# A change to a kernel

A Trainium2 kernel in Tile for eight cores. Each change is traced through the code before it is run; then its result is given, and at the end why.

## The inputs

From the reference program:

~~~python
kernel_name = 'mk_prb_d2_jaxref_r4_662963'
~~~

The reference program's inputs, by name, type and shape, before any split over the cores:

~~~text
L0_attn_x: bfloat16 [8, 512, 256]
L0_attn_w_down_q: bfloat16 [128, 256]
L0_attn_w_down_kv: bfloat16 [128, 256]
L0_attn_w_up_q: bfloat16 [1024, 128]
L0_attn_w_up_k: bfloat16 [1024, 128]
L0_attn_w_up_v: bfloat16 [1024, 128]
L0_attn_w_out: bfloat16 [256, 1024]
L0_attn_ln_scale: bfloat16 [256]
L0_attn_ln_bias: bfloat16 [256]
L0_ffn_w1: bfloat16 [1024, 256]
L0_ffn_b1: bfloat16 [1024]
L0_ffn_w2: bfloat16 [256, 1024]
L0_ffn_b2: bfloat16 [256]
L1_attn_Wq: bfloat16 [256, 256]
L1_attn_Wk: bfloat16 [256, 256]
L1_attn_Wv: bfloat16 [256, 256]
L1_attn_Wo: bfloat16 [256, 256]
L1_ffn_Wg: bfloat16 [256, 8]
L1_ffn_bg: bfloat16 [8]
L1_ffn_W1: bfloat16 [8, 256, 1024]
L1_ffn_b1: bfloat16 [8, 1024]
L1_ffn_W2: bfloat16 [8, 1024, 256]
L1_ffn_b2: bfloat16 [8, 256]
~~~

## The kernel

This version passes the check below.

~~~python
import numpy as np
import concourse.bass as bass
from concourse import mybir
F32 = mybir.dt.float32
F32R = mybir.dt.float32r
BF = mybir.dt.bfloat16
FH = mybir.dt.float16
A = mybir.AluOpType
AF = mybir.ActivationFunctionType
AX = mybir.AxisListType.X
S, D, H, DH, NP = 512, 256, 16, 64, 8
EPS = 1e-5
def input_shard_spec():
    return {"L0_attn_x": (("core_a", "core_b", "hbm"), None, None)}
def _rope_tables():
    inv = 1.0 / 10000.0 ** (np.arange(0, 64, 2, dtype=np.float32) / 64)
    fr = np.outer(np.arange(S, dtype=np.float32), inv)
    cos = np.concatenate([np.cos(fr), np.cos(fr)], -1)[:, ::2].T
    sin = np.concatenate([np.sin(fr), np.sin(fr)], -1)[:, ::2].T
    ct = np.concatenate([cos] * 4, 0)
    st = np.concatenate([-sin, sin, -sin, sin], 0)
    return ct.astype(np.float32), st.astype(np.float32)
def kernel(tc, ins, outs):
    nc = tc.nc
    ACT, DVE, POOL, PE = nc.scalar, nc.vector, nc.gpsimd, nc.tensor
    ct_np, st_np = _rope_tables()
    rope_d = nc.inline_tensor(np.stack([ct_np, st_np], 1))
    ident_d = nc.inline_tensor(np.eye(128, dtype=np.float32))
    bdm = np.zeros((128, 4, 17), np.float32)
    for h in range(4):
        bdm[32 * h : 32 * h + 32, h] = 1
    tri = (np.arange(128)[:, None] <= np.arange(128)[None, :]).astype(np.float32)
    mask_d = nc.inline_tensor(np.concatenate([bdm.reshape(128, 68), tri], 1))
    pi = np.arange(128)
    ohm = np.zeros((128, 512), np.float32)
    ohm[:, 0:128] = pi[:, None] % 16 == pi[None, :] % 16
    ohm[:, 128:256] = pi[:, None] < pi[None, :]
    ohm[:, 256:320] = (pi[:, None] // 16 == (np.arange(64) % 8)[None, :])
    ohm[:, 320:352] = 512 * (np.arange(32) % 8)[None, :] + 1
    route_d = nc.inline_tensor(ohm)
    iota_d = nc.inline_tensor(np.broadcast_to(np.arange(512, dtype=np.float16), (128, 512)).copy())
    from contextlib import ExitStack
    with ExitStack() as es:
        cp = es.enter_context(tc.sbuf_pool(name="const", bufs=1))
        l0_es = es.enter_context(ExitStack())
        lp = l0_es.enter_context(tc.sbuf_pool(name="l0", bufs=1))
        early_es = l0_es.enter_context(ExitStack())
        ep = early_es.enter_context(tc.sbuf_pool(name="early", bufs=1))
        ps2 = es.enter_context(tc.psum_pool(name="ps2", bufs=2))
        ps1 = es.enter_context(tc.psum_pool(name="ps1", bufs=2))
        psS = es.enter_context(tc.psum_pool(name="psS", bufs=2))
        def P2(name="p2"):
            return ps2.tile([128, 2, 512], F32, name="p2")
        def P1(shape=None, dt=F32):
            return ps1.tile(shape or [128, 512], dt, name="p1")
        alt = [0]
        def PA(shape=None, dt=F32):
            alt[0] ^= 1
            return P1(shape, dt) if alt[0] else PS(shape, dt)
        def PS(shape=None, dt=F32):
            return psS.tile(shape or [128, 512], dt, name="s")
        def sb(shape, dt, name):
            return cp.tile(shape, dt, name=name)
        def l0(shape, dt, name, **kw):
            return lp.tile(shape, dt, name=name, **kw)
        def el(shape, dt, name):
            return ep.tile(shape, dt, name=name)
        flip = [0]
        def evac(out, in_, eng=None):
            if eng is None:
                flip[0] ^= 1
                eng = "v" if flip[0] else "s"
            if eng == "v":
                DVE.tensor_copy(out, in_)
            else:
                ACT.copy(out, in_)
        xb = el([128, 4, D], BF, "xb")
        nc.sync.dma_start(out=xb[:], in_=ins["L0_attn_x"][0].rearrange("(t p) d -> p t d", p=128))
        identf = sb([128, 128], F32, "identf")
        nc.scalar.dma_start(out=identf[:], in_=ident_d[:, :])
        wdn = el([128, 2, D], BF, "wdn")
        nc.scalar.dma_start(out=wdn[:, 0, :], in_=ins["L0_attn_w_down_q"][:, :])
        nc.scalar.dma_start(out=wdn[:, 1, :], in_=ins["L0_attn_w_down_kv"][:, :])
        vec = el([128, 128], BF, "vec")
        nc.scalar.dma_start(out=vec[0:64, :], in_=ins["L1_ffn_b1"][:, :].rearrange("e (f p) -> (e f) p", p=128))
        nc.scalar.dma_start(out=vec[64:72, :], in_=ins["L0_ffn_b1"][:].rearrange("(f p) -> f p", p=128))
        nc.scalar.dma_start(out=vec[72:74, :], in_=ins["L0_attn_ln_scale"][:].rearrange("(f p) -> f p", p=128))
        nc.scalar.dma_start(out=vec[74:76, :], in_=ins["L0_attn_ln_bias"][:].rearrange("(f p) -> f p", p=128))
        wup = []
        for nm in ("q", "k", "v"):
            t = el([128, 8, 128], BF, "wup" + nm)
            nc.sync.dma_start(out=t[:], in_=ins["L0_attn_w_up_" + nm][:, :].rearrange("(a p) c -> p a c", p=128))
            wup.append(t)
        rope = l0([128, 2, S], F32, "rope")
        nc.sync.dma_start(out=rope[:], in_=rope_d[:, :, :])
        w1 = el([128, 8, D], BF, "w1")
        nc.sync.dma_start(out=w1[:], in_=ins["L0_ffn_w1"][:, :].rearrange("(a p) d -> p a d", p=128))
        w2 = el([128, 2, 1024], BF, "w2")
        nc.sync.dma_start(out=w2[:], in_=ins["L0_ffn_w2"][:, :].rearrange("(a p) d -> p a d", p=128))
        wout = el([128, 2, 1024], BF, "wout")
        nc.sync.dma_start(out=wout[:], in_=ins["L0_attn_w_out"][:, :].rearrange("(a p) d -> p a d", p=128))
        b2row = sb([1, D], BF, "b2row")
        nc.sync.dma_start(out=b2row[:], in_=ins["L0_ffn_b2"][:].rearrange("(o d) -> o d", o=1))
        wl1 = sb([128, 4, 2, D], BF, "wl1")
        for i, nm in enumerate(("Wq", "Wk", "Wv", "Wo")):
            nc.sync.dma_start(out=wl1[:, i], in_=ins["L1_attn_" + nm][:, :].rearrange("(a p) d -> p a d", p=128))
        wg = sb([128, 2, 8], BF, "wg")
        nc.sync.dma_start(out=wg[:], in_=ins["L1_ffn_Wg"][:, :].rearrange("(a p) e -> p a e", p=128))
        bgr = sb([1, 8], BF, "bgr")
        nc.sync.dma_start(out=bgr[:], in_=ins["L1_ffn_bg"][:].rearrange("(o d) -> o d", o=1))
        b2e = sb([8, D], BF, "b2e")
        nc.sync.dma_start(out=b2e[:], in_=ins["L1_ffn_b2"][:, :])
        masks = sb([128, 196], F32, "masks")
        nc.sync.dma_start(out=masks[:], in_=mask_d[:, :])
        route = sb([128, 512], F32, "route")
        nc.sync.dma_start(out=route[:], in_=route_d[:, :])
        iota = sb([128, 512], FH, "iota")
        nc.sync.dma_start(out=iota[:], in_=iota_d[:, :])
        W1 = sb([128, 8, 2, 1024], BF, "W1")
        W2 = sb([128, 8, 8, D], BF, "W2")
        for e in range(8):
            nc.sync.dma_start(out=W1[:, e], in_=ins["L1_ffn_W1"][e].rearrange("(a p) f -> p a f", p=128))
            nc.sync.dma_start(out=W2[:, e], in_=ins["L1_ffn_W2"][e].rearrange("(a p) d -> p a d", p=128))
        identb = sb([128, 128], BF, "identb")
        ACT.copy(identb[:], identf[:])
        identh = sb([128, 128], FH, "identh")
        POOL.tensor_copy(identh[:], identf[:])
        onesb = sb([1, 128], BF, "onesb")
        POOL.memset(onesb[:], 1.0)
        onesf = sb([1, 128], F32, "onesf")
        POOL.memset(onesf[:], 1.0)
        vaug = l0([128, 4, H, 65], BF, "vaug")
        POOL.memset(vaug[:, :, :, 64:65], 1.0)
        mhalf = sb([128, 4], F32, "mhalf")
        POOL.memset(mhalf[:], -0.5)
        st6 = sb([128, 4, 6], F32, "st6")
        mv = sb([128, 4, 2], F32, "mv")
        for t in range(4):
            DVE.bn_stats(st6[:, t], xb[:, t])
            DVE.bn_aggr(mv[:, t], st6[:, t])
        ve = sb([128, 4], F32, "ve")
        r1 = sb([128, 4], F32, "r1")
        r2 = sb([128, 4], F32, "r2")
        DVE.tensor_scalar(ve[:], mv[:, :, 1], EPS, None, op0=A.add)
        POOL.tensor_tensor(r1[:], ve[:], mhalf[:], op=A.pow)
        DVE.tensor_tensor(r2[:], r1[:], r1[:], op=A.mult)
        DVE.tensor_tensor(r2[:], r2[:], mv[:, :, 1], op=A.mult)
        DVE.tensor_scalar(r2[:], r2[:], EPS, None, op0=A.add)
        POOL.tensor_tensor(r2[:], r2[:], mhalf[:], op=A.pow)
        xn = el([128, 4, D], F32, "xn")
        xnh = el([128, 4, D], FH, "xnh")
        xh = el([128, 4, D], F32, "xh")
        xr = sb([128, 4, D], F32, "xr")
        for t in range(4):
            DVE.tensor_scalar(xn[:, t], xb[:, t], mv[:, t, 0:1], r1[:, t : t + 1], op0=A.subtract, op1=A.mult)
            DVE.tensor_scalar(xh[:, t], xn[:, t], r2[:, t : t + 1], None, op0=A.mult)
        vecp = PA([128, 128], BF)
        PE.transpose(vecp[:, 0:76], vec[0:76, :], identb[0:76, 0:76])
        vecT = sb([128, 76], F32, "vecT")
        ACT.copy(vecT[:], vecp[:, 0:76])
        hT = el([128, 2, S], F32, "hT")
        for k in range(2):
            p = PA()
            for t in range(4):
                PE.transpose(p[:, t * 128 : t * 128 + 128], xh[:, t, k * 128 : k * 128 + 128], identf[:])
            ACT.activation(hT[:, k], p[:], AF.Identity, scale=vecT[:, 72 + k : 73 + k], bias=vecT[:, 74 + k : 75 + k])
        wdT = el([128, 2, 2, 128], F32, "wdT")
        p = PA([128, 512], BF)
        for i in range(2):
            for k in range(2):
                PE.transpose(p[:, (2 * i + k) * 128 : (2 * i + k) * 128 + 128], wdn[:, i, k * 128 : k * 128 + 128], identb[:])
        DVE.tensor_copy(wdT[:], p[:].rearrange("p (a b c) -> p a b c", a=2, b=2))
        cT = []
        for i in range(2):
            p = PA()
            for k in range(2):
                PE.matmul(p[:], lhsT=wdT[:, i, k], rhs=hT[:, k], start=k == 0, stop=k == 1)
            c = l0([128, S], F32R, f"cT{i}")
            ACT.copy(c[:], p[:])
            cT.append(c)
        wuT = []
        for i in range(2):
            t = l0([128, 2, H, 2, 32], F32R, f"wuT{i}")
            for half in range(2):
                p = PA([128, 512], BF)
                for a in range(4):
                    PE.transpose(p[:, a * 128 : a * 128 + 128], wup[i][:, half * 4 + a, :], identb[:])
                pv = p[:].rearrange("p (h j two) -> p h two j", h=8, two=2)
                DVE.tensor_copy(t[:, 0, half * 8 : half * 8 + 8], pv)
                ACT.copy(t[:, 1, half * 8 : half * 8 + 8, 0], pv[:, :, 1])
                ACT.copy(t[:, 1, half * 8 : half * 8 + 8, 1], pv[:, :, 0])
            wuT.append(t)
        wvT = el([128, 1024], F32R, "wvT")
        for half in range(2):
            p = PA([128, 512], BF)
            for a in range(4):
                PE.transpose(p[:, a * 128 : a * 128 + 128], wup[2][:, half * 4 + a, :], identb[:])
            ACT.copy(wvT[:, half * 512 : half * 512 + 512], p[:])
        for t in range(4):
            p = P2()
            for half in range(2):
                PE.matmul(p[:, half], lhsT=cT[1][:, t * 128 : t * 128 + 128], rhs=wvT[:, half * 512 : half * 512 + 512], start=True, stop=True)
            ACT.copy(vaug[:, t, :, 0:64], p[:].rearrange("p a (h d) -> p (a h) d", d=64))
        xnT = el([128, 2, S], FH, "xnT")
        for t in range(4):
            POOL.tensor_copy(xnh[:, t], xn[:, t])
            POOL.tensor_tensor(xr[:, t], xn[:, t], xb[:, t], op=A.add)
        for k in range(2):
            p = PA([128, 512], FH)
            for t in range(4):
                PE.transpose(p[:, t * 128 : t * 128 + 128], xnh[:, t, k * 128 : k * 128 + 128], identh[:])
            ACT.copy(xnT[:, k], p[:])
        qk = [[None] * NP, [None] * NP]
        def make_qk(pr, i):
            src = []
            ts = []
            for v in range(2):
                p = P1()
                PE.matmul(p[:], lhsT=wuT[i][:, v, 2 * pr : 2 * pr + 2], rhs=cT[i][:], start=True, stop=True)
                t = l0([128, S], F32, "t%d%d" % (i, v), bufs=2 - i)
                if i == 0:
                    DVE.tensor_tensor(t[:], p[:], rope[:, v], op=A.mult)
                else:
                    ACT.copy(t[:], p[:])
                    POOL.tensor_tensor(t[:], t[:], rope[:, v], op=A.mult)
                ts.append(t)
            r = l0([128, S], F32R, "qk%d" % i, bufs=3)
            POOL.tensor_tensor(r[:], ts[0][:], ts[1][:], op=A.add)
            qk[i][pr] = r
        make_qk(0, 1)
        make_qk(0, 0)
        a1 = sb([128, 8], F32, "a1")
        DVE.tensor_reduce(a1[:], w1[:], axis=AX, op=A.add, apply_absolute_value=True)
        DVE.tensor_scalar(a1[:], a1[:], 1.0 / 256, None, op0=A.mult)
        s1 = w1
        ACT.sign(w1[:], w1[:])
        s2 = el([128, 2, 1024], FH, "s2")
        ACT.sign(s2[:], w2[:])
        a2 = sb([128, 2], F32, "a2")
        DVE.tensor_reduce(a2[:], w2[:], axis=AX, op=A.add, apply_absolute_value=True)
        DVE.tensor_scalar(a2[:], a2[:], 1.0 / 1024, None, op0=A.mult)
        for k in range(2):
            DVE.tensor_scalar(s2[:, k], s2[:, k], a2[:, k : k + 1], None, op0=A.mult)
        s1T = el([128, 2, 1024], FH, "s1T")
        for k in range(2):
            for half in range(2):
                p = PA([128, 512], BF)
                for a in range(4):
                    PE.transpose(p[:, a * 128 : a * 128 + 128], s1[:, half * 4 + a, k * 128 : k * 128 + 128], identb[:])
                evac(s1T[:, k, half * 512 : half * 512 + 512], p[:])
        s2T = l0([128, 8, D], FH, "s2T")
        woT = l0([128, 8, D], FH, "woT")
        for f in range(0, 8, 2):
            p = PA([128, 512], FH)
            for j in range(2):
                for k in range(2):
                    PE.transpose(p[:, (2 * j + k) * 128 : (2 * j + k) * 128 + 128], s2[:, k, (f + j) * 128 : (f + j) * 128 + 128], identh[:])
            evac(s2T[:, f : f + 2], p[:].rearrange("p (a b) -> p a b", a=2))
            p = PA([128, 512], BF)
            for j in range(2):
                for k in range(2):
                    PE.transpose(p[:, (2 * j + k) * 128 : (2 * j + k) * 128 + 128], wout[:, k, (f + j) * 128 : (f + j) * 128 + 128], identb[:])
            evac(woT[:, f : f + 2], p[:].rearrange("p (a b) -> p a b", a=2))
        gT = l0([128, 8, S], FH, "gT")
        for f in range(8):
            p = PA()
            for k in range(2):
                PE.matmul(p[:], lhsT=s1T[:, k, f * 128 : f * 128 + 128], rhs=xnT[:, k], start=k == 0, stop=k == 1)
            ACT.activation(gT[:, f], p[:], AF.Gelu, scale=a1[:, f : f + 1], bias=vecT[:, 64 + f : 65 + f])
        early_es.close()
        wp = l0_es.enter_context(tc.sbuf_pool(name="late", bufs=1, reuse_waits="tile"))
        M = l0([128, NP, 4, 2], BF, "M")
        o_sb = wp.tile([128, 4, 1024], FH, name="o_sb")
        PTs = {}
        def do_s(pr, u):
            qt, hh = divmod(u, 2)
            q, k = qk[0][pr], qk[1][pr]
            p = PS()
            PE.matmul(p[:], lhsT=q[64 * hh : 64 * hh + 64, qt * 128 : qt * 128 + 128], rhs=k[64 * hh : 64 * hh + 64, :], start=True, stop=True)
            DVE.tensor_reduce(M[:, pr, qt, hh : hh + 1], p[:], axis=AX, op=A.max, negate=True)
        def do_t(pr, kt):
            q, k = qk[0][pr], qk[1][pr]
            p = P2()
            for hh in range(2):
                PE.matmul(p[:, hh], lhsT=k[64 * hh : 64 * hh + 64, kt * 128 : kt * 128 + 128], rhs=q[64 * hh : 64 * hh + 64, :], start=True, stop=False)
            for hh in range(2):
                for qt in range(4):
                    PE.matmul(p[:, hh, qt * 128 : qt * 128 + 128], lhsT=M[:, pr, qt, hh : hh + 1].to_broadcast([128, 128]), rhs=identb[:], start=False, stop=qt == 3)
            e = wp.tile([128, 2, S], BF, name="PT", bufs=8)
            ACT.activation(e[:], p[:], AF.Exp, scale=0.125)
            PTs[pr, kt] = e
        def do_pv(pr, hh):
            h = 2 * pr + hh
            p = P1([128, 4, 65])
            for qt in range(4):
                for kt in range(4):
                    PE.matmul(p[:, qt], lhsT=PTs[pr, kt][:, hh, qt * 128 : qt * 128 + 128], rhs=vaug[:, kt, h], start=kt == 0, stop=kt == 3)
            rc = wp.tile([128, 4], F32, name="rc", bufs=4)
            DVE.reciprocal(rc[:], p[:, :, 64])
            if hh == 0:
                DVE.tensor_tensor(o_sb[:, :, h * 64 : h * 64 + 64], p[:, :, 0:64], rc[:].unsqueeze(2).to_broadcast([128, 4, 64]), op=A.mult)
            else:
                for qt in range(4):
                    ACT.activation(o_sb[:, qt, h * 64 : h * 64 + 64], p[:, qt, 0:64], AF.Copy, scale=rc[:, qt : qt + 1])
        make_qk(1, 1)
        make_qk(1, 0)
        for u in range(8):
            do_s(0, u)
        for pr in range(NP + 1):
            for u in range(4):
                if pr < NP:
                    do_t(pr, u)
                if pr + 1 < NP:
                    do_s(pr + 1, 2 * u)
                    do_s(pr + 1, 2 * u + 1)
                if u < 2 and pr + 2 < NP:
                    make_qk(pr + 2, 1 - u)
                if u >= 2 and pr >= 1:
                    do_pv(pr - 1, u - 2)
        oT = wp.tile([128, 8, S], FH, name="oT")
        for f in range(8):
            p = PA([128, 512], FH)
            for t in range(4):
                PE.transpose(p[:, t * 128 : t * 128 + 128], o_sb[:, t, f * 128 : f * 128 + 128], identh[:])
            evac(oT[:, f], p[:])
        x1 = sb([128, 4, D], F32, "x1")
        mv2 = sb([128, 4, 2], F32, "mv2")
        for t in range(4):
            p = PA([128, D])
            for f in range(8):
                PE.matmul(p[:], lhsT=gT[:, f, t * 128 : t * 128 + 128], rhs=s2T[:, f], start=f == 0, stop=False)
            PE.matmul(p[:], lhsT=onesb[:], rhs=b2row[:], start=False, stop=False)
            for f in range(8):
                PE.matmul(p[:], lhsT=oT[:, f, t * 128 : t * 128 + 128], rhs=woT[:, f], start=False, stop=f == 7)
            DVE.tensor_tensor(x1[:, t], p[:], xr[:, t], op=A.add)
            DVE.bn_stats(st6[:, t], x1[:, t])
            DVE.bn_aggr(mv2[:, t], st6[:, t])
        l0_es.close()
        wp = es.enter_context(tc.sbuf_pool(name="l1", bufs=1, reuse_waits="tile"))
        lv = wp.tile([128, 4, H, 17], BF, name="lv")
        POOL.memset(lv[:, :, :, 16:17], 1.0)
        lqk = wp.tile([128, 4, 2, H, 32], BF, name="lqk")
        POOL.memset(lqk[:], 0.0)
        DVE.tensor_scalar(ve[:], mv2[:, :, 1], EPS, None, op0=A.add)
        rr = wp.tile([128, 4], F32, name="rr")
        POOL.tensor_tensor(rr[:], ve[:], mhalf[:], op=A.pow)
        y = wp.tile([128, 4, D], F32, name="y")
        for t in range(4):
            DVE.tensor_scalar(y[:, t], x1[:, t], mv2[:, t, 0:1], rr[:, t : t + 1], op0=A.subtract, op1=A.mult)
        yT = wp.tile([128, 2, S], F32, name="yT")
        yTb = wp.tile([128, 2, S], BF, name="yTb")
        for k in range(2):
            p = PA()
            for t in range(4):
                PE.transpose(p[:, t * 128 : t * 128 + 128], y[:, t, k * 128 : k * 128 + 128], identf[:])
            DVE.tensor_copy(yT[:, k], p[:])
            ACT.copy(yTb[:, k], p[:])
        wgf = wp.tile([128, 2, 8], F32, name="wgf")
        POOL.tensor_copy(wgf[:], wg[:])
        bgf = wp.tile([1, 8], F32, name="bgf")
        POOL.tensor_copy(bgf[:], bgr[:])
        sel = wp.tile([128, 4, 8], F32, name="sel")
        mx8 = wp.tile([128, 4, 8], F32, name="mx8")
        p = PA([128, 4, 8])
        for t in range(4):
            for k in range(2):
                PE.matmul(p[:, t], lhsT=yT[:, k, t * 128 : t * 128 + 128], rhs=wgf[:, k], start=k == 0, stop=False)
            PE.matmul(p[:, t], lhsT=onesf[:], rhs=bgf[:], start=False, stop=True)
        for t in range(4):
            DVE.max(mx8[:, t], p[:, t])
            DVE.tensor_scalar(sel[:, t], p[:, t], mx8[:, t, 1:2], None, op0=A.is_ge)
        selT = wp.tile([8, S], BF, name="selT")
        p = PA([8, 512])
        for t in range(4):
            PE.transpose(p[:, t * 128 : t * 128 + 128], sel[:, t], identf[:])
        DVE.tensor_copy(selT[:], p[:])
        yb = wp.tile([128, 4, D], BF, name="yb")
        POOL.tensor_copy(yb[:], y[:])
        selb = wp.tile([128, 4, 8], BF, name="selb")
        DVE.tensor_copy(selb[:], sel[:])
        trib = wp.tile([128, 128], BF, name="trib")
        POOL.tensor_copy(trib[:], route[:, 128:256])
        onesq = wp.tile([128, 128], BF, name="onesq")
        POOL.memset(onesq[:], 1.0)
        p = PA([128, 5, 8])
        for t in range(5):
            last = 3 if t == 4 else t
            for j in range(last + 1):
                tri_j = j == t
                PE.matmul(p[:, t], lhsT=(trib if tri_j else onesq)[:], rhs=selb[:, j], start=j == 0, stop=j == last)
        cnt = wp.tile([1, 8], mybir.dt.int32, name="cnt")
        DVE.tensor_scalar(cnt[:], p[0:1, 4], 1.0, None, op0=A.max)
        posm = wp.tile([128, 4, 8], F32, name="posm")
        gsl = wp.tile([128, 4, 8], F32, name="gsl")
        DVE.scalar_tensor_tensor(posm[:], p[:, 0:4], 1.0, sel[:], op0=A.add, op1=A.mult)
        DVE.tensor_scalar(posm[:], posm[:], -1.0, None, op0=A.add)
        DVE.tensor_tensor(gsl[:], p[:, 0:4], route[:, 320:352].rearrange("p (t e) -> p t e", t=4), op=A.add)
        DVE.tensor_tensor(gsl[:], gsl[:], sel[:], op=A.mult)
        top = wp.tile([128, 4, 8], F32, name="top")
        for t in range(4):
            DVE.max(top[:, t], gsl[:, t])
        bm = wp.tile([128, 2, 4, 8], F32, name="bm")
        DVE.tensor_tensor(bm[:], top[:, :, 0:2].rearrange("p t w -> p w t").unsqueeze(3).to_broadcast([128, 2, 4, 8]), route[:, 256:320].rearrange("p (w t j) -> p w t j", w=2, t=4), op=A.mult)
        p = PA([128, 64])
        PE.matmul(p[:], lhsT=route[:, 0:128], rhs=bm[:].rearrange("p w t j -> p (w t j)"), start=True, stop=True)
        idx = wp.tile([128, 64], mybir.dt.uint16, name="idx")
        DVE.tensor_scalar(idx[:], p[:], 2.0, -2.0, op0=A.mult, op1=A.add)
        ybuf = wp.tile([128, 4096, 2], BF, name="ybuf")
        DVE.memset(ybuf[:], 0.0)
        shp = {}
        for eng, key in ((PE, "pe"), (ACT, "act"), (DVE, "dve")):
            for e in range(8):
                n = eng.value_load(cnt[0:1, e : e + 1], min_val=1, max_val=512)
                regs = [eng.shape_register(e)]
                pats = [[(1, n)]]
                if key != "pe":
                    regs += [eng.shape_register(8 + e), eng.shape_register(16 + e)]
                    pats += [[(1, n), (512, 2)], [(2, n), (1, 2)]]
                eng.move_shape(regs, pats)
                shp[key, e] = regs
        wl1T = wp.tile([128, 2, 1024], BF, name="wl1T")
        for k in range(2):
            for half in range(2):
                p = PA([128, 512], BF)
                for j in range(2):
                    for a in range(2):
                        PE.transpose(p[:, (2 * j + a) * 128 : (2 * j + a) * 128 + 128], wl1[:, 2 * half + j, a, k * 128 : k * 128 + 128], identb[:])
                evac(wl1T[:, k, half * 512 : half * 512 + 512], p[:])
        for t in range(4):
            p = P2()
            for k in range(2):
                PE.matmul(p[:, 0], lhsT=yTb[:, k, t * 128 : t * 128 + 128], rhs=wl1T[:, k, 0:512], start=k == 0, stop=k == 1)
            for k in range(2):
                PE.matmul(p[:, 1, 0:256], lhsT=yTb[:, k, t * 128 : t * 128 + 128], rhs=wl1T[:, k, 512:768], start=k == 0, stop=k == 1)
            m = wp.tile([128, 512], F32, name="elm", bufs=2)
            ACT.activation(m[:], p[:, 0], AF.Relu, scale=-1.0)
            ACT.activation(m[:], m[:], AF.Exp, scale=-1.0)
            DVE.scalar_tensor_tensor(lqk[:, t, :, :, 0:16].rearrange("p a h d -> p (a h) d"), p[:, 0].rearrange("p (h d) -> p h d", d=16), 0.0, m[:].rearrange("p (h d) -> p h d", d=16), op0=A.max, op1=A.add)
            ACT.copy(lv[:, t, :, 0:16], p[:, 1, 0:256].rearrange("p (h d) -> p h d", d=16))
        lT = wp.tile([128, 2, 4, S], BF, name="lT")
        for i in range(2):
            for g in range(4):
                p = PA([128, 512], BF)
                for t in range(4):
                    PE.transpose(p[:, t * 128 : t * 128 + 128], lqk[:, t, i, 4 * g : 4 * g + 4], identb[:])
                evac(lT[:, i, g], p[:])
        bd = wp.tile([128, 3, 4, 68], BF, name="bd")
        bdf = wp.tile([128, 2, 4, 68], F32, name="bdf")
        bdmask = masks[:, 0:68].unsqueeze(1).to_broadcast([128, 4, 68])
        for c in range(3):
            p = PA([128, 4, 68])
            for g in range(4):
                PE.matmul(p[:, g], lhsT=lqk[:, c, 1, 4 * g : 4 * g + 4], rhs=lv[:, c, 4 * g : 4 * g + 4], start=True, stop=True)
            if c == 0:
                DVE.tensor_tensor(bdf[:, 0], p[:], bdmask, op=A.mult)
                POOL.tensor_copy(bd[:, 0], bdf[:, 0])
            else:
                tmp = wp.tile([128, 4, 68], F32, name="bdt", bufs=2)
                DVE.tensor_tensor(tmp[:], p[:], bdmask, op=A.mult)
                POOL.tensor_tensor(bdf[:, c % 2], tmp[:], bdf[:, (c + 1) % 2], op=A.add)
                POOL.tensor_copy(bd[:, c], bdf[:, c % 2])
        AT = wp.tile([128, 4, 4, 4, 128], BF, name="AT")
        trim = masks[:, 68:196].unsqueeze(1).to_broadcast([128, 4, 128])
        for g in range(4):
            for hp in range(2):
                p = P2()
                for c in range(4):
                    for hh in range(2):
                        b = 32 * (2 * hp + hh)
                        PE.matmul(p[:, hh, c * 128 : c * 128 + 128], lhsT=lT[b : b + 32, 1, g, c * 128 : c * 128 + 128], rhs=lT[b : b + 32, 0, g, c * 128 : c * 128 + 128], start=True, stop=True, tile_position=(b, 0))
                for hh in range(2):
                    DVE.tensor_tensor(AT[:, g, 2 * hp + hh], p[:, hh].rearrange("p (c t) -> p c t", c=4), trim, op=A.mult)
        lo = wp.tile([128, 4, D], BF, name="lo")
        for c in range(4):
            p = PA([128, H, 17])
            for g in range(4):
                if c:
                    PE.matmul(p[:, 4 * g : 4 * g + 4], lhsT=lT[:, 0, g, c * 128 : c * 128 + 128], rhs=bd[:, c - 1, g], start=True, stop=False)
                for hh in range(4):
                    PE.matmul(p[:, 4 * g + hh], lhsT=AT[:, g, hh, c], rhs=lv[:, c, 4 * g + hh], start=c == 0, stop=c == 0 or hh == 3)
            dn = wp.tile([128, H], F32, name="dn", bufs=2)
            DVE.tensor_scalar(dn[:], p[:, :, 16], 1e-6, None, op0=A.max)
            DVE.reciprocal(dn[:], dn[:])
            DVE.tensor_tensor(lo[:, c].rearrange("p (h d) -> p h d", d=16), p[:, :, 0:16], dn[:].unsqueeze(2).to_broadcast([128, H, 16]), op=A.mult)
        loT = wp.tile([128, 2, S], BF, name="loT")
        for k in range(2):
            p = PA([128, 512], BF)
            for t in range(4):
                PE.transpose(p[:, t * 128 : t * 128 + 128], lo[:, t, k * 128 : k * 128 + 128], identb[:])
            evac(loT[:, k], p[:])
        acc = wp.tile([128, 4, D], F32, name="acc")
        for t in range(4):
            p = PA([128, D])
            for k in range(2):
                PE.matmul(p[:], lhsT=loT[:, k, t * 128 : t * 128 + 128], rhs=wl1T[:, k, 768:1024], start=k == 0, stop=False)
            PE.matmul(p[:], lhsT=selT[:, t * 128 : t * 128 + 128], rhs=b2e[:], start=False, stop=True)
            DVE.tensor_tensor(acc[:, t], p[:], x1[:, t], op=A.add)
        ob = wp.tile([128, 4, D], BF, name="ob")
        for e in range(8):
            rp = shp["pe", e][0]
            rd = shp["dve", e]
            ra = shp["act", e]
            selm = wp.tile([128, 4, S], BF, name="selm", bufs=2)
            for t in range(4):
                DVE.tensor_scalar(selm[:, t].shape_from_register(rd[0]), iota[:].shape_from_register(rd[0]), posm[:, t, e : e + 1], None, op0=A.is_equal)
            pg = P2()
            for k in range(2):
                for t in range(4):
                    PE.matmul(pg[:, k].shape_from_register(rp), lhsT=yb[:, t, k * 128 : k * 128 + 128], rhs=selm[:, t].shape_from_register(rp), start=t == 0, stop=t == 3)
            xg = wp.tile([128, 2, S], BF, name="xg", bufs=2)
            ACT.activation(xg[:].shape_from_register(ra[1]), pg[:].shape_from_register(ra[1]), AF.Copy)
            hTe = wp.tile([128, 8, S], BF, name="hTe", bufs=2)
            for f in range(8):
                p = PA()
                for k in range(2):
                    PE.matmul(p[:].shape_from_register(rp), lhsT=W1[:, e, k, f * 128 : f * 128 + 128], rhs=xg[:, k].shape_from_register(rp), start=k == 0, stop=k == 1)
                bias = vecT[:, 8 * e + f : 8 * e + f + 1]
                if f % 2:
                    ACT.activation(hTe[:, f].shape_from_register(ra[0]), p[:].shape_from_register(ra[0]), AF.Relu, bias=bias)
                else:
                    DVE.tensor_scalar(hTe[:, f].shape_from_register(rd[0]), p[:].shape_from_register(rd[0]), bias, 0.0, op0=A.add, op1=A.max)
            py = P2()
            for k in range(2):
                for f in range(8):
                    PE.matmul(py[:, k].shape_from_register(rp), lhsT=W2[:, e, f, k * 128 : k * 128 + 128], rhs=hTe[:, f].shape_from_register(rp), start=f == 0, stop=f == 7)
            yslots = ybuf[:, 512 * e : 512 * e + 512]
            DVE.tensor_copy(yslots.rearrange("p s k -> p k s").shape_from_register(rd[2]), py[:].shape_from_register(rd[1]))
        gth = []
        for w in range(2):
            g = wp.tile([128, S, 2], BF, name="gth%d" % w)
            POOL.indirect_copy(g[:], ybuf[:], idx[:, 32 * w : 32 * w + 32], i_know_this_is_slow=True)
            gth.append(g)
        for t in range(4):
            p = PA([128, D])
            for k in range(2):
                for w in range(2):
                    PE.matmul(p[:, k * 128 : k * 128 + 128], lhsT=gth[w][:, t * 128 : t * 128 + 128, k], rhs=identb[:], start=w == 0, stop=w == 1)
            DVE.tensor_tensor(ob[:, t], p[:], acc[:, t], op=A.add)
        every = W1[:, 0:4].rearrange("p a b (t d) -> p (a b) t d", t=4)
        with tc.collective(replica_groups=[list(range(8))], shared_outs=[W1[:, 0:4]], sems=1) as cc:
            (recv,) = cc.sems
            cc.remote_dma_broadcast_einops(every.rearrange("p r t d -> p r (t d)"), ob[:].rearrange("p t d -> p (t d)"), remote_sem=recv, repeat="R p f -> S p R f")
            cc.wait_inc(recv, 16, acquire=[W1[:, 0:4]])
        for r in range(8):
            eng = (nc.sync, nc.scalar)[r % 2]
            eng.dma_start(out=outs[0][r].rearrange("(t p) d -> p t d", p=128), in_=every[:, r])
~~~

## The check

Each version is built for the chip and then run in the instruction-level simulator with its race detector on. The run must end, and the outputs must be finite and agree with the reference within bounds. A version can fail by a data race, a semaphore race, a deadlock, NaN or inf, wrong values, a read of memory that it has not written, or a refusal by the build. The simulator fills memory that was never written with NaN and refuses most reads of bytes that still belong to an earlier tile. Tile gives a tile its slot at its first write; tiles of one tag take their slots in the order in which the code first writes them, while other ready work may be reordered; a deadlock over slots is found when the kernel is built. The race detector takes semaphore waits and drains, with what follows from them, as order. Queue order serves between TensorE's matmuls and transposes, except in the row-tile case below; on another engine it does not order a compute instruction's write after an earlier compute instruction's read, whatever the distance. It also counts as data races, when nothing orders them, two engines on one PSUM bank and 32-partition quadrant, reads included; two matmuls from different row tiles of one tiling mode into one bank and quadrant; and two Pool instructions in which different Q7 cores both read or both write the same 16 partitions, the cores being counted from each operand's start partition. A wait on an engine's compute instruction covers its earlier compute instructions. Most reads of SBUF or PSUM bytes last written under another tensor's name are refused, padding included.

## Change 1, to the kernel above

~~~diff
--- before.py
+++ after.py
@@ -36,7 +36,9 @@
     ohm[:, 0:128] = pi[:, None] % 16 == pi[None, :] % 16
     ohm[:, 128:256] = pi[:, None] < pi[None, :]
     ohm[:, 256:320] = (pi[:, None] // 16 == (np.arange(64) % 8)[None, :])
-    ohm[:, 320:352] = 512 * (np.arange(32) % 8)[None, :] + 1
+    ohm[:, 320:328] = np.arange(8)[None, :]
+    ohm[:, 328:336] = pi[:, None] + 128 * np.arange(8)[None, :]
+    ohm[:, 336:344] = 1
     route_d = nc.inline_tensor(ohm)
     iota_d = nc.inline_tensor(np.broadcast_to(np.arange(512, dtype=np.float16), (128, 512)).copy())
     from contextlib import ExitStack
@@ -366,9 +368,19 @@
             for k in range(2):
                 PE.matmul(p[:, t], lhsT=yT[:, k, t * 128 : t * 128 + 128], rhs=wgf[:, k], start=k == 0, stop=False)
             PE.matmul(p[:, t], lhsT=onesf[:], rhs=bgf[:], start=False, stop=True)
-        for t in range(4):
-            DVE.max(mx8[:, t], p[:, t])
-            DVE.tensor_scalar(sel[:, t], p[:, t], mx8[:, t, 1:2], None, op0=A.is_ge)
+        gt = wp.tile([128, 4, 8], F32, name="gt")
+        DVE.tensor_copy(gt[:], p[:])
+        ix = wp.tile([128, 4, 8], mybir.dt.uint16, name="ix")
+        ixf = wp.tile([128, 4, 2], F32, name="ixf")
+        eq = wp.tile([128, 2, 4, 8], F32, name="eq")
+        for t in range(4):
+            DVE.max(mx8[:, t], gt[:, t])
+            DVE.max_index(ix[:, t], mx8[:, t], gt[:, t])
+        DVE.tensor_copy(ixf[:], ix[:, :, 0:2])
+        e8 = route[:, 320:328].unsqueeze(1).to_broadcast([128, 4, 8])
+        for w in range(2):
+            DVE.tensor_tensor(eq[:, w], e8, ixf[:, :, w : w + 1].to_broadcast([128, 4, 8]), op=A.is_equal)
+        DVE.tensor_tensor(sel[:], eq[:, 0], eq[:, 1], op=A.add)
         selT = wp.tile([8, S], BF, name="selT")
         p = PA([8, 512])
         for t in range(4):
@@ -390,34 +402,47 @@
                 PE.matmul(p[:, t], lhsT=(trib if tri_j else onesq)[:], rhs=selb[:, j], start=j == 0, stop=j == last)
         cnt = wp.tile([1, 8], mybir.dt.int32, name="cnt")
         DVE.tensor_scalar(cnt[:], p[0:1, 4], 1.0, None, op0=A.max)
+        nf = wp.tile([128, 8], F32, name="nf")
+        off = wp.tile([128, 9], F32, name="off")
+        offi = wp.tile([1, 8], mybir.dt.int32, name="offi")
+        DVE.tensor_copy(nf[:], p[:, 4])
+        DVE.memset(off[:, 0:1], 0.0)
+        DVE.tensor_tensor_scan(off[:, 1:9], route[:, 336:344], nf[:], 0.0, op0=A.mult, op1=A.add)
+        DVE.tensor_copy(offi[:], off[0:1, 0:8])
         posm = wp.tile([128, 4, 8], F32, name="posm")
         gsl = wp.tile([128, 4, 8], F32, name="gsl")
         DVE.scalar_tensor_tensor(posm[:], p[:, 0:4], 1.0, sel[:], op0=A.add, op1=A.mult)
         DVE.tensor_scalar(posm[:], posm[:], -1.0, None, op0=A.add)
-        DVE.tensor_tensor(gsl[:], p[:, 0:4], route[:, 320:352].rearrange("p (t e) -> p t e", t=4), op=A.add)
-        DVE.tensor_tensor(gsl[:], gsl[:], sel[:], op=A.mult)
-        top = wp.tile([128, 4, 8], F32, name="top")
-        for t in range(4):
-            DVE.max(top[:, t], gsl[:, t])
-        bm = wp.tile([128, 2, 4, 8], F32, name="bm")
-        DVE.tensor_tensor(bm[:], top[:, :, 0:2].rearrange("p t w -> p w t").unsqueeze(3).to_broadcast([128, 2, 4, 8]), route[:, 256:320].rearrange("p (w t j) -> p w t j", w=2, t=4), op=A.mult)
-        p = PA([128, 64])
-        PE.matmul(p[:], lhsT=route[:, 0:128], rhs=bm[:].rearrange("p w t j -> p (w t j)"), start=True, stop=True)
-        idx = wp.tile([128, 64], mybir.dt.uint16, name="idx")
-        DVE.tensor_scalar(idx[:], p[:], 2.0, -2.0, op0=A.mult, op1=A.add)
-        ybuf = wp.tile([128, 4096, 2], BF, name="ybuf")
-        DVE.memset(ybuf[:], 0.0)
+        DVE.tensor_tensor(gsl[:], p[:, 0:4], off[:, 0:8].unsqueeze(1).to_broadcast([128, 4, 8]), op=A.add)
+        slots = wp.tile([128, 2, 4], F32, name="slots")
+        slotb = wp.tile([128, 2, 4], FH, name="slotb")
+        for w in range(2):
+            DVE.tensor_tensor(eq[:, w], eq[:, w], gsl[:], op=A.mult)
+        DVE.tensor_reduce(slots[:], eq[:], axis=AX, op=A.add)
+        DVE.tensor_copy(slotb[:], slots[:])
         shp = {}
         for eng, key in ((PE, "pe"), (ACT, "act"), (DVE, "dve")):
             for e in range(8):
                 n = eng.value_load(cnt[0:1, e : e + 1], min_val=1, max_val=512)
                 regs = [eng.shape_register(e)]
                 pats = [[(1, n)]]
-                if key != "pe":
+                if key == "act":
                     regs += [eng.shape_register(8 + e), eng.shape_register(16 + e)]
-                    pats += [[(1, n), (512, 2)], [(2, n), (1, 2)]]
+                    pats += [[(1, n), (512, 2)], [(1, n), (1536, 2)]]
                 eng.move_shape(regs, pats)
                 shp[key, e] = regs
+        offr = [ACT.value_load(offi[0:1, e : e + 1], min_val=0, max_val=1024) for e in range(8)]
+        sbc = wp.tile([128, 2, S], FH, name="sbc")
+        p = PA([128, 2, S], FH)
+        for w in range(2):
+            for t in range(4):
+                PE.transpose(p[:, w, t * 128 : t * 128 + 128], slotb[:, w, t : t + 1].to_broadcast([128, 128]), identh[:])
+        DVE.tensor_copy(sbc[:], p[:])
+        ssel = wp.tile([128, 8, S], FH, name="ssel")
+        for c in range(8):
+            sq = wp.tile([128, 2, S], FH, name="sq", bufs=1)
+            DVE.tensor_scalar(sq[:], sbc[:], route[:, 328 + c : 329 + c], None, op0=A.is_equal)
+            (POOL if c % 2 else DVE).tensor_tensor(ssel[:, c], sq[:, 0], sq[:, 1], op=A.add)
         wl1T = wp.tile([128, 2, 1024], BF, name="wl1T")
         for k in range(2):
             for half in range(2):
@@ -496,6 +521,7 @@
             PE.matmul(p[:], lhsT=selT[:, t * 128 : t * 128 + 128], rhs=b2e[:], start=False, stop=True)
             DVE.tensor_tensor(acc[:, t], p[:], x1[:, t], op=A.add)
         ob = wp.tile([128, 4, D], BF, name="ob")
+        yT2 = wp.tile([128, 2, 1536], FH, name="yT2")
         for e in range(8):
             rp = shp["pe", e][0]
             rd = shp["dve", e]
@@ -523,18 +549,17 @@
             for k in range(2):
                 for f in range(8):
                     PE.matmul(py[:, k].shape_from_register(rp), lhsT=W2[:, e, f, k * 128 : k * 128 + 128], rhs=hTe[:, f].shape_from_register(rp), start=f == 0, stop=f == 7)
-            yslots = ybuf[:, 512 * e : 512 * e + 512]
-            DVE.tensor_copy(yslots.rearrange("p s k -> p k s").shape_from_register(rd[2]), py[:].shape_from_register(rd[1]))
-        gth = []
-        for w in range(2):
-            g = wp.tile([128, S, 2], BF, name="gth%d" % w)
-            POOL.indirect_copy(g[:], ybuf[:], idx[:, 32 * w : 32 * w + 32], i_know_this_is_slow=True)
-            gth.append(g)
+            ACT.activation(yT2[:, :, bass.ds(offr[e], 512)], py[:], AF.Copy)
+        ysl = wp.tile([128, 8, D], FH, name="ysl")
+        for c in range(8):
+            p = PA([128, D], FH)
+            for k in range(2):
+                PE.transpose(p[:, k * 128 : k * 128 + 128], yT2[:, k, c * 128 : c * 128 + 128], identh[:])
+            DVE.tensor_copy(ysl[:, c], p[:])
         for t in range(4):
             p = PA([128, D])
-            for k in range(2):
-                for w in range(2):
-                    PE.matmul(p[:, k * 128 : k * 128 + 128], lhsT=gth[w][:, t * 128 : t * 128 + 128, k], rhs=identb[:], start=w == 0, stop=w == 1)
+            for c in range(8):
+                PE.matmul(p[:], lhsT=ssel[:, c, t * 128 : t * 128 + 128], rhs=ysl[:, c], start=c == 0, stop=c == 7)
             DVE.tensor_tensor(ob[:, t], p[:], acc[:, t], op=A.add)
         every = W1[:, 0:4].rearrange("p a b (t d) -> p (a b) t d", t=4)
         with tc.collective(replica_groups=[list(range(8))], shared_outs=[W1[:, 0:4]], sems=1) as cc:
~~~

### Trace

**Step 1, the hunks.**
- `ohm` columns 320:352 become expert numbers (320:328), slot numbers `pi + 128*c` (328:336) and ones (336:344).
- Gating: the logits are copied to `gt`. `max` and `max_index` give `ix`, then `ixf`, `eq` and `sel`.
- Routing: `nf`, `off`, `offi`, a new `gsl`, `slots` and `slotb` appear. `top`, `bm`, `idx` and `ybuf` go. The ACT shape patterns change and DVE keeps only one.
- ACT loads eight offsets `offr`. `sbc` is copied from one PSUM bank of fp16, and `ssel` is built through `sq`.
- `yT2` [128, 2, 1536] fp16 is allocated.
- In the expert loop the DVE copy to `ybuf` is replaced by an ACT copy of `py[:]` to a register offset. The gathers become sixteen transposes to `ysl` and an eight-matmul sum for each t.

**Step 2, the table.** Does a surviving reader use the old 320:352 meaning? The old reader, the `gsl` add, is rewritten to use `off`. New readers are `route[:, 320:328]`, `336:344` and `328 + c` for c = 0..7, ending at 335. All lie within written columns, and 344:352 is zero and unread. Columns 256:320 merely lose their reader.

**Step 3, gating.** `gt` is written whole from `p[:]` before `max`. `max_index(ix[:, t], mx8[:, t], gt[:, t])` writes eight uint16 indices per t, and `ixf` takes the first two. For w = 0, `e8` [128,4,8] is compared with `ixf[:, :, 0:1]` broadcast to the same shape, giving a one-hot; w = 1 gives the second. `sel` is their sum. Exactly two experts per token follow, so counts total 1024. `sel` keeps three readers: the `selT` transposes, `selb` and `posm`.

**Step 4, offsets.** The t = 4 column group sums `onesq` over j = 0..3, so every partition holds the counts in `p[:, 4]`, and `nf` is the same on all partitions. The scan runs state = 1*state + nf from 0.0, so `off[:, 1:9]` holds inclusive sums and `off[:, 0:1]` is memset to 0. With counts near 128 each, `off` reads 0, 128, 256, ... 896, 1024. `offi` copies the first eight. At most 1024 results, inside `max_val=1024`, and 1024 + 512 = 1536 closes the bound of `yT2`.

Two SBUF inputs in the scan both start at partition 0, so the two-quadrant hang does not arise. Each of the `gsl` and `nf` reads has a single PSUM input.

**Step 5, slots.** `eq[:, w] *= gsl` leaves one nonzero candidate in eight, and the X reduction gives `slots` [128,2,4], values 0..1023. fp16 holds integers to 2048 exactly, so `slotb` is exact. The reduction writes fp32.

**Step 6, `sbc`.** `PA([128, 2, S], FH)` is 2*512*2 = 2048 bytes: exactly one bank. Each transpose takes a [128,128] broadcast of one column. Output row m, column n is slot n, so every partition sees every token's slot. The output is dense, even in length and starts on 256-byte multiples, so the pairing of 2-byte elements in a PE transpose, which the Trainium skill describes on its PSUM page, puts each element right. `sq` compares with `p + 128c`; `ssel[:, c]` adds the w halves. `sq` has one buffer, and each next DVE write waits on the add before it, whether on POOL or DVE. No ring arises, since that add depends on nothing later.

**Step 7, space.** Const tiles, padded to 32 bytes, add to 85,248. The common l1 tiles add to 102,720. The removed ones were 16,384 + 4,096 + 128 + 256 + 128 = 20,992. The new ones are `sbc` 2,048, `ssel` 8,192, `sq` 2,048, `yT2` 6,144, `ysl` 4,096 and 672 of small tiles: 23,200. The sum is 211,168, against about 208 KiB. It fits with about 1,600 to spare, on the printed lines.

**Step 8, shape registers.** DVE now makes only `rd[0]`; both remaining DVE uses, in `selm` and `hTe`, take `rd[0]`. ACT uses `ra[0]` and `ra[1]`; `ra[2]` (1536 step) is set and never read. PE uses `rp`. The unused register harms nothing.

**Step 9, the expert output.** Who wrote the bytes that this line reads?
`ACT.activation(yT2[:, :, bass.ds(offr[e], 512)], py[:], AF.Copy)`
The source is all of `py`: 2 banks of 512 fp32 columns. The writers are
`PE.matmul(py[:, k].shape_from_register(rp), ...)`
with `rp` holding `[(1, n)]`, n being `cnt[e]`. For e = 0 and n near 128, k = 0 writes columns 0..127 of the first bank and k = 1 columns 0..127 of the second. Columns 128..511 of each bank get nothing under the name `py`.

Does something else fill them? `py = P2()` takes a slot of tag `p2`, two buffers. Earlier holders are the `AT` score tiles, which wrote all 512 columns, and then `pg`, which also wrote only n columns. So the tail of `py` holds bytes last written as an `AT` tile. There is no memset of `py`, and matmul `start` flags clear bits, not data, as the Trainium skill's PSUM page says.

Could n be 512 for every expert? Counts sum to 1024 over eight experts, so at most two can be 512, and `cnt` forced to at least 1 does not change this. Some expert must read a tail. The removed line read through `rd[1]`, `[(1, n), (512, 2)]`, and so stayed within n columns; the new one does not. Under the stated check such a read is refused at the first expert with n < 512.

**Step 10, does overwriting help?** In `yT2` the stale tail at off[e]+n.. is overwritten by expert e+1, starting exactly at off[e+1]. Columns past 1024 are never read. The final values would therefore be sound on a chip: finite stale data, discarded. That concerns the result, not the read, which is refused before it is discarded.

**Step 11, the rest.** The `yT2` writes overlap at unknown offsets, all on ACT, and Tile tracks write after write. The transposes to `ysl` read columns 0..1023 after all eight. `ssel` and `ysl` are both fp16, and the sum runs c = 0..7 with one start and one stop. `ob` is written whole, and the collective is untouched.

**Step 12, weighing.** Gating, offsets, slots and space close. One fault is certain on every schedule: the full-width ACT read of `py` whose columns n..511 were last written under an earlier tile's name. It is not a build matter: the simulator is what refuses such a read. The forecast is a refused read in the expert loop.

Verdict before the run: it reads memory that it has not written, or goes out of bounds (chance of passing: 6 in 100).

### Result

The version read memory that it had not written, or went out of bounds.

~~~text
concourse.bass_interp.WorkerFailure: Worker process crashed during simulation: 1 (exit code 1), 2 (exit code 1), 3 (exit code 1), 4 (exit code 1), 5 (exit code 1), 6 (exit code 1), 7 (exit code 1), 8 (exit code 1)
Worker 1 raised RuntimeError: Attempt to read data for psum tensor p2_2704 (id: 247) accessed memory that's potentially conflicting with
- p2_2511 (line 55, id: 227)
(The other workers' errors are in this exception's `raised`, and on stderr.)
~~~

## Trying a fix

Step 9 found this fault: p2_2704, the tensor being read, is likely the first `py`, and p2_2511, made at line 55 in `P2`, is likely the earlier `AT` score tile. A memset of `py` before its matmuls supplies columns n..511, keeping the full-width ACT copy.

~~~diff
--- before.py
+++ after.py
@@ -547,4 +547,5 @@
                     DVE.tensor_scalar(hTe[:, f].shape_from_register(rd[0]), p[:].shape_from_register(rd[0]), bias, 0.0, op0=A.add, op1=A.max)
             py = P2()
+            DVE.memset(py[:], 0.0)
             for k in range(2):
                 for f in range(8):
~~~

Both banks of `py` are then written in full under its own name, and the `start` matmuls overwrite columns 0..n-1. The zeros copied past off[e]+n are overwritten by later experts or lie past column 1023, which nothing reads. No space is added, and the memset waits only for the slot's earlier readers. The remaining risk is a hidden fault in the register-offset writes, `max_index` or the fp16 sum. Chance of passing: 77 in 100.

The patched version passed the check.

The run confirms that memory written under the name `py` ends the refusal, and that the offset writes and the fp16 sum agree with the reference in the simulator; the patched version was not run on a chip. The patch cures the fault. It adds an order: the `py` matmuls now wait for a DVE memset. Reading through `ra[1]` and writing through the unused `ra[2]` is another place to mend, not run.

## Why change 1 failed

The rule that decides is the stated check: most reads of bytes last written under another tensor's name are refused, this full-width ACT copy's among them, whatever becomes of the values. Before the change the copy read through `rd[1]`, `[(1, n), (512, 2)]`, and so kept to the columns that the register-shaped matmuls had written.

By the code a chip would likely get right values from the failing version too (not run): expert e+1 starts at off[e+1], which is never past off[e] + n, and overwrites the tail, and columns past 1023 are never read.

The trace in hindsight. The forecast was right, and step 9 decided it. Two side remarks are loose: step 2 leaves out that `route` columns 0:128 also lose their reader, and in step 5 the one candidate is itself zero for slot 0, which the sum still gives correctly. Recounted: 85,248 const, 102,720 common, 20,992 removed and 23,200 new bytes, so 211,168 against about 208 KiB; the fp16 bank of 2048 bytes; 1024 + 512 = 1536. Step 10's overwrite argument holds from the code. No run of the failing version got past the refused read; the patched version passed with zeros in the tail where stale data stood. The failing run shows that the build accepted the space and operands, and the patched version keeps that space total.

To carry over. When a copy from PSUM loses its shape register so that it can write to a register offset, compare its full source width with the columns that the register-shaped matmuls wrote. A later overwrite of the surplus does not make the read legal under this check.
